# Reworked start of the last batch's drain: attention-output evacuation split across engines, and bias-first accumulation of the output projection

A Trainium2 kernel in raw Bass, reviewed for correctness before it was run.

## The reference

~~~python
import numpy as np
import jax
import jax.numpy as jnp
def _softmax(x, axis=-1):
    return jax.nn.softmax(x, axis=axis)
def _gelu(x):
    return jax.nn.gelu(x, approximate=True)
def _silu(x):
    return jax.nn.silu(x)
def _sigmoid(x):
    return jax.nn.sigmoid(x)
def _layernorm(x, axis=-1, eps=1e-05):
    m = jnp.mean(x, axis=axis, keepdims=True)
    v = jnp.var(x, axis=axis, keepdims=True)
    return (x - m) / jnp.sqrt(v + eps)
def _scatter_add(tgt, idx, src, axis=0):
    return tgt.at[idx].add(src)
def _segment_sum(src, seg, n):
    return jax.ops.segment_sum(src, seg, n)
kernel_name = 'mk_sandwich_d1_jaxref_r8_a7edcb'
def setup_inputs(seed: int=0):
    np.random.seed(seed)
    _w = jnp.asarray
    def _L0_attn_setup():
        import math
        import jax, jax.numpy as jnp
        import numpy as np
        B, T, E, H, L = (2, 256, 128, 16, 128)
        key = jax.random.key(seed)
        ks = jax.random.split(key, 11)
        w = lambda k, shape: jax.random.normal(k, shape, jnp.float32) * 0.02
        return {'x': jax.random.normal(ks[0], (B, T, E), jnp.float32), 'Wq': w(ks[1], (E, E)), 'bq': jnp.zeros((E,), jnp.float32), 'Wk': w(ks[2], (E, E)), 'bk': jnp.zeros((E,), jnp.float32), 'Wv': w(ks[3], (E, E)), 'bv': jnp.zeros((E,), jnp.float32), 'Wl': w(ks[4], (E, L)), 'bl': jnp.zeros((L,), jnp.float32), 'Wo': w(ks[5], (L, E)), 'bo': jnp.zeros((E,), jnp.float32)}
    _L0_attn_in = _L0_attn_setup()
    def _L0_ffn_setup():
        import jax, jax.numpy as jnp
        import numpy as np
        DIM = 128
        def _reference_tuple_inner(x, W_r, W_k, W_v, mu_r, mu_k):
            B, T, C = x.shape
            x_prev = jnp.concatenate([jnp.zeros((B, 1, C), x.dtype), x[:, :-1, :]], axis=1)
            xr = mu_r * x + (1.0 - mu_r) * x_prev
            xk = mu_k * x + (1.0 - mu_k) * x_prev
            r = jax.nn.sigmoid(jnp.einsum('btc,dc->btd', xr, W_r))
            k = jnp.einsum('btc,dc->btd', xk, W_k)
            k_act = jnp.square(jax.nn.relu(k))
            out = r * jnp.einsum('btc,dc->btd', k_act, W_v)
            new_state = x[:, -1, :]
            return (out, new_state)
        key = jax.random.key(seed)
        ks = jax.random.split(key, 6)
        B, T, C = (8, 256, DIM)
        x = jax.random.normal(ks[0], (B, T, C), dtype=jnp.float32)
        s = 1.0 / np.sqrt(C)
        W_r = jax.random.uniform(ks[1], (C, C), jnp.float32, -s, s)
        W_k = jax.random.uniform(ks[2], (C, C), jnp.float32, -s, s)
        W_v = jax.random.uniform(ks[3], (C, C), jnp.float32, -s, s)
        mu_r = jax.random.uniform(ks[4], (C,), jnp.float32)
        mu_k = jax.random.uniform(ks[5], (C,), jnp.float32)
        return {'x': x, 'W_r': W_r, 'W_k': W_k, 'W_v': W_v, 'mu_r': mu_r, 'mu_k': mu_k}
    _L0_ffn_in = _L0_ffn_setup()
    _d = {'L0_attn_x': _L0_attn_in['x'], 'L0_attn_Wq': _L0_attn_in['Wq'], 'L0_attn_bq': _L0_attn_in['bq'], 'L0_attn_Wk': _L0_attn_in['Wk'], 'L0_attn_bk': _L0_attn_in['bk'], 'L0_attn_Wv': _L0_attn_in['Wv'], 'L0_attn_bv': _L0_attn_in['bv'], 'L0_attn_Wl': _L0_attn_in['Wl'], 'L0_attn_bl': _L0_attn_in['bl'], 'L0_attn_Wo': _L0_attn_in['Wo'], 'L0_attn_bo': _L0_attn_in['bo'], 'L0_ffn_W_r': _L0_ffn_in['W_r'], 'L0_ffn_W_k': _L0_ffn_in['W_k'], 'L0_ffn_W_v': _L0_ffn_in['W_v'], 'L0_ffn_mu_r': _L0_ffn_in['mu_r'], 'L0_ffn_mu_k': _L0_ffn_in['mu_k']}
    _x0 = _d['L0_attn_x']
    _d['L0_attn_x'] = jax.random.normal(jax.random.fold_in(jax.random.key(seed), 1), (4, 512, 128), dtype=_x0.dtype)
    del _x0
    return _d
def reference(L0_attn_x, L0_attn_Wq, L0_attn_bq, L0_attn_Wk, L0_attn_bk, L0_attn_Wv, L0_attn_bv, L0_attn_Wl, L0_attn_bl, L0_attn_Wo, L0_attn_bo, L0_ffn_W_r, L0_ffn_W_k, L0_ffn_W_v, L0_ffn_mu_r, L0_ffn_mu_k):
    def _L0_attn_ref(x, Wq, bq, Wk, bk, Wv, bv, Wl, bl, Wo, bo):
        import math
        import jax, jax.numpy as jnp
        import numpy as np
        B, T, E, H, L = (2, 256, 128, 16, 128)
        b, t, e = x.shape
        hd = e // H
        lhd = L // H
        scale = 1.0 / math.sqrt(hd)
        q = (x @ Wq + bq).reshape(b, t, H, hd).transpose(0, 2, 1, 3)
        k = ((x @ Wk + bk) @ Wl + bl).reshape(b, t, H, lhd).transpose(0, 2, 1, 3)
        v = ((x @ Wv + bv) @ Wl + bl).reshape(b, t, H, lhd).transpose(0, 2, 1, 3)
        attn = jax.nn.softmax(jnp.einsum('bhqd,bhkd->bhqk', q, k) * scale, axis=-1)
        out = jnp.einsum('bhqk,bhkd->bhqd', attn, v)
        out = out.transpose(0, 2, 1, 3).reshape(b, t, L)
        return out @ Wo + bo
    def _L0_ffn_ref(x, W_r, W_k, W_v, mu_r, mu_k):
        import jax, jax.numpy as jnp
        import numpy as np
        DIM = 128
        def _reference_tuple_inner(x, W_r, W_k, W_v, mu_r, mu_k):
            B, T, C = x.shape
            x_prev = jnp.concatenate([jnp.zeros((B, 1, C), x.dtype), x[:, :-1, :]], axis=1)
            xr = mu_r * x + (1.0 - mu_r) * x_prev
            xk = mu_k * x + (1.0 - mu_k) * x_prev
            r = jax.nn.sigmoid(jnp.einsum('btc,dc->btd', xr, W_r))
            k = jnp.einsum('btc,dc->btd', xk, W_k)
            k_act = jnp.square(jax.nn.relu(k))
            out = r * jnp.einsum('btc,dc->btd', k_act, W_v)
            new_state = x[:, -1, :]
            return (out, new_state)
        return _reference_tuple_inner(x, W_r, W_k, W_v, mu_r, mu_k)[0]
    x = L0_attn_x
    x = x + _layernorm(_L0_attn_ref(_layernorm(x, axis=-1), L0_attn_Wq, L0_attn_bq, L0_attn_Wk, L0_attn_bk, L0_attn_Wv, L0_attn_bv, L0_attn_Wl, L0_attn_bl, L0_attn_Wo, L0_attn_bo), axis=-1)
    x = x + _layernorm(_L0_ffn_ref(_layernorm(x, axis=-1), L0_ffn_W_r, L0_ffn_W_k, L0_ffn_W_v, L0_ffn_mu_r, L0_ffn_mu_k), axis=-1)
    return x
_drawn_inputs = setup_inputs
def setup_inputs(seed=0):
    import zlib
    import numpy as np
    out = dict(_drawn_inputs(seed))
    spreads = {'L0_attn_bq': (0.0, 2.0),
     'L0_attn_bk': (0.0, 2.0),
     'L0_attn_bv': (0.0, 0.1),
     'L0_attn_bl': (0.0, 0.1),
     'L0_attn_bo': (0.0, 0.1)}
    factors = {'L0_attn_Wq': 8.0, 'L0_attn_Wk': 8.0, 'L0_attn_Wv': 8.0}
    for name, (base, spread) in spreads.items():
        noise = np.random.default_rng([zlib.crc32(name.encode()), seed]).standard_normal(out[name].shape)
        drawn = base * np.exp(spread * noise) if base else spread * noise
        out[name] = jnp.asarray(drawn.astype(out[name].dtype))
    for name, factor in factors.items():
        out[name] = (out[name] * factor).astype(out[name].dtype)
    return out
~~~

## The kernel before

This version passed the check below.

Parts that the change does not touch are left out, as marked.

~~~python
import concourse.bass as bass
from concourse import mybir
from contextlib import ExitStack
def sandwich_kernel(nc, x, Wq, bq, Wk, bk, Wv, bv, Wl, bl, Wo, bo, W_r, W_k, W_v, mu_r, mu_k, out):
    fp32 = mybir.dt.float32
    bf16 = mybir.dt.bfloat16
    u32 = mybir.dt.uint32
    ALU = mybir.AluOpType
    ACT = mybir.ActivationFunctionType
    AX = mybir.AxisListType
    ds = bass.ds
    NB, T, E = x.shape
    H = 16
    D = E // H
    P = 128
    NT = T // P
    GH = 4
    NG = H // GH
    BLK = NG * NT
    LEAD = 6
    PARTS = 3
    ROWS = PARTS * PARTS * D
    KEXP = ROWS + PARTS
    PAD = 64
    QUAD = 32
    SCALE = float(D) ** -0.5
    EPS = 1e-5
    MINUS_ONES = 0xBF80BF80
    ctx = ExitStack()
    with ctx:
        def sb(name, shape, dt=fp32):
            return ctx.enter_context(nc.sbuf_tensor(name, shape, dt))
        def pb(name, shape, dt=fp32):
            return ctx.enter_context(nc.psum_tensor(name, shape, dt))
        def sem(name):
            return ctx.enter_context(nc.semaphore(name))
        q_scr = nc.dram_tensor("q_scr", [NB, PARTS, D, H, T], bf16, kind="Internal").ap()
        k_scr = nc.dram_tensor("k_scr", [NB, PARTS, D, H, T], bf16, kind="Internal").ap()
# ... lines 39 to 41 left out
        WQ, WK, WV, WL, WO, WR, WKF, WVF = range(8)
        w_T = sb("w_T", [P, 5, E])
        T_WK, T_WV, T_WR, T_WKF, T_WVF = range(5)
        w_kl = sb("w_kl", [P, 2, E])
        vec = sb("vec", [P, 8])
        V_BQ, V_BK, V_BV, V_BL, V_MR, V_MK = range(6)
# ... lines 48 to 73 left out
        QS = [sb(f"QS{g}", [P, GH, T], bf16) for g in range(NG)]
        KS = [sb(f"KS{g}", [P, GH, T], bf16) for g in range(NG)]
# ... lines 76 to 78 left out
        MC = GH * NT
# ... lines 80 to 164 left out
        LW = 1 + PARTS
# ... lines 166 to 176 left out
        e_rdy = sem("e_rdy")
        pv_done = sem("pv_done")
        o_tak = sem("o_tak")
        on_rdy = sem("on_rdy")
# ... lines 181 to 184 left out
        y_rdy = sem("y_rdy")
        y_tak = sem("y_tak")
        y_st = sem("y_st")
        y_ve = sem("y_ve")
        y_rs = sem("y_rs")
        y_nm = sem("y_nm")
        y_nb = sem("y_nb")
        y_z = sem("y_z")
        x1_rdy = sem("x1_rdy")
        x1_st = sem("x1_st")
        x1_ve = sem("x1_ve")
        x1_rs = sem("x1_rs")
        x1_nm = sem("x1_nm")
        x1_nb = sem("x1_nb")
        x1_h = sem("x1_h")
        x1T_rdy = sem("x1T_rdy")
        x1T_tak = sem("x1T_tak")
        d_rdy = sem("d_rdy")
        xk_rdy = sem("xk_rdy")
        xr_rdy = sem("xr_rdy")
        kf_rdy = sem("kf_rdy")
        kf_tak = sem("kf_tak")
        ka_rdy = sem("ka_rdy")
        r_rdy = sem("r_rdy")
        r_tak = sem("r_tak")
        f_rdy = sem("f_rdy")
        f_tak = sem("f_tak")
        f_st = sem("f_st")
        f_ve = sem("f_ve")
        f_rs = sem("f_rs")
        f_nm = sem("f_nm")
        f_nb = sem("f_nb")
        f_z = sem("f_z")
        out_rdy = sem("out_rdy")
        out_wr = sem("out_wr")
        HALF = NT // 2
        z_w = sem("z_w")
        z_c = sem("z_c")
        z_o = sem("z_o")
        z_on = sem("z_on")
        z_rec = sem("z_rec")
        z_oq = sem("z_oq")
        z_oT = sem("z_oT")
        z_oTc = sem("z_oTc")
        z_yp = sem("z_yp")
        z_yst = sem("z_yst")
        z_yve = sem("z_yve")
        z_yrs = sem("z_yrs")
        z_x1 = sem("z_x1")
        z_1st = sem("z_1st")
        z_1ve = sem("z_1ve")
        z_1rs = sem("z_1rs")
        z_1h = sem("z_1h")
        z_xT = sem("z_xT")
        z_xs = sem("z_xs")
        z_r = sem("z_r")
        z_kf = sem("z_kf")
        z_er = sem("z_er")
        z_relu = sem("z_relu")
        z_ka = sem("z_ka")
        z_fp = sem("z_fp")
        z_f = sem("z_f")
        z_fst = sem("z_fst")
        z_fve = sem("z_fve")
        z_frs = sem("z_frs")
        z_fc = sem("z_fc")
        z_out = sem("z_out")
        z_wr = sem("z_wr")
        z_bank = {"on": (psA[:, 0, 0, :], psA[:, 0, 1, :]), "oT": (psA[:, 1, 0, :], psA[:, 1, 1, :]),
                  "y": (psB[:, 0, :], psB[:, 1, :]), "x1T": (psM[:, :], psO[:, :])}
        z_bank.update({"r": z_bank["on"], "kf": z_bank["oT"], "f": z_bank["y"]})
        def z_cols(u):
            return slice(HALF * P * u, HALF * P * (u + 1))
        def z_tiles(u):
            return range(HALF * u, HALF * (u + 1))
        JOBS = [("F", "on-1", on_tak, NG, 0), ("M", "m1", m_tak, NG, 2), ("F", "oT", oT_tak, 1, 0),
                ("F", "y", y_tak, 1, 0), ("N", "on0", on_tak, NG, 1), ("M", "m2", m_tak, NG, 3),
                ("F", "x1T", x1T_tak, 1, 0), ("N", "on1", on_tak, NG, 2), ("M", "m3", m_tak, NG, 4),
                ("F", "r", r_tak, 1, 0), ("F", "kf", kf_tak, 1, 0), ("F", "f", f_tak, 1, 0),
                ("L", "m4", m_tak, NG, 5), ("N", "on2", on_tak, NG, 3)]
        PE_AT = {"on-1": (2, 1), "m1": (2, 4), "oT": (3, 0), "y": (3, 3), "on0": (5, 1), "m2": (6, 2),
                 "x1T": (8, 4), "on1": (9, 1), "m3": (10, 3), "r": (10, 4), "kf": (11, 3),
                 "f": (13, 0), "m4": (14, 3), "on2": (15, 0)}
        ACT_AT = {"o-1": (1, 1), "m1": (3, 0), "oT": (3, 1), "o0": (5, 0), "m2": (7, 0), "x1T": (9, 0),
                  "o1": (9, 0), "m3": (10, 1), "r": (11, 0), "kf": (12, 0), "o2": (13, 0),
                  "m4": (15, 0)}
        DVE_AT = {"on-1": (2, 0), "y": (3, 1), "y_stats0": (3, 1), "y_stats1": (3, 1), "on0": (5, 1),
                  "x1_stats0": (6, 1), "x1_stats1": (6, 1), "xr": (9, 1), "on1": (9, 1), "xk": (10, 1),
                  "f": (13, 1),
                  "f_stats0": (13, 1), "on2": (15, 0), "f_stats1": (15, 1)}
        JOBS.sort(key=lambda j: PE_AT[j[1]])
        def job_before(b, job, first, last):
            have = [j for j in JOBS if not (first and j[0] == "F") and not (last and j[0] == "L")]
# ... lines 278 to 284 left out
        TAIL = BLK - LEAD
# ... lines 286 to 291 left out
        def _(sp):
# ... lines 293 to 313 left out
            def load_q(b, g):
                src = q_scr[ds(b, 1), :, :, GH * g:GH * (g + 1), :]
                sp.dma_start(QS[g][0:ROWS, :, :].rearrange("p h n -> p (h n)"),
                             src.rearrange("a i d h n -> (a i d) (h n)").unsqueeze(1)
                             .broadcast_to([PARTS * D, PARTS, GH * T])).then_inc(ld[g], 16)
            def load_k(b, g):
                src = k_scr[ds(b, 1), :, :, GH * g:GH * (g + 1), :]
# ... lines 321 to 354 left out
            def batch(b, first, last):
                for g in range(NG):
                    if g < NG - 1 or not last:
                        put_maxima(b * NG + (g + 1), (g + 1) % NG)
                    if not last:
                        sp.wait_ge(b_rdy, b * (BLK * GH) + GH * NT * (g + 1))
                        load_q(b + 1, g)
                        load_k(b + 1, g)
# ... lines 363 to 368 left out
            for u in range(2):
                sp.wait_ge(z_out, u + 1)
                sp.dma_start(out[NB - 1, z_cols(u), :].rearrange("(t p) c -> p t c", p=P),
                             out_sb[:, HALF * u:HALF * (u + 1), :]).then_inc(z_wr, 16)
            sp.wait_ge(out_wr, 16 * (NB - 1))
            sp.wait_ge(z_wr, 16 * 2)
        @block.gpsimd
        def _(pool):
# ... lines 377 to 387 left out
            link(last)
            def copy(dst, src, free):
                return nc.gpsimd.tensor_tensor(dst, src, one[:, :].broadcast_to([P, free]), ALU.mult)
            def rstd_x(b):
# ... lines 392 to 417 left out
            def v_group(b, g, first):
                if not first:
                    pool.wait_ge(pv_done, b * BLK + (NT * (g + 1) - BLK))
                v = v_st[:, ds(b, 1), :].rearrange("p a (t h d) -> p (a t) h d", t=NT, h=H)
                nc.gpsimd.tensor_tensor(Vg[:, g, :, :, 0:D], v[:, :, GH * g:GH * (g + 1), :],
                                        one[:, :].unsqueeze(2).unsqueeze(3).broadcast_to([P, NT, GH, D]),
                                        ALU.mult).then_inc(vg_rdy, 1)
            def split_maxima(n, g):
# ... lines 426 to 428 left out
                m, r = mx[:, g % 2, :], mr[:, g % 2, :]
                copy(mm[:, 0:MC], m, MC).then_inc(m_p0, 1)
                pool.wait_ge(m_p0, n + 1)
                nc.gpsimd.tensor_tensor(r, m, mm[:, 0:MC], ALU.subtract).then_inc(m_r1, 1)
                pool.wait_ge(m_r1, n + 1)
                copy(mm[:, MC:2 * MC], r, MC).then_inc(m_p1, 1)
                pool.wait_ge(m_p1, n + 1)
                nc.gpsimd.tensor_tensor(mm[:, 2 * MC:3 * MC], r, mm[:, MC:2 * MC],
# ... lines 437 to 523 left out
            def z_rstd(u, stats, mv, ve, rs, v_sem, r_sem):
                h = slice(HALF * u, HALF * (u + 1))
                pool.wait_ge(stats, 2 * HALF * (u + 1))
                nc.gpsimd.tensor_tensor(ve[:, h], mv[:, h, 1], eps[:, h], ALU.add).then_inc(v_sem, 1)
                pool.wait_ge(v_sem, u + 1)
# ... lines 529 to 540 left out
        def _(act):
            for i, w in ((WO, Wo), (WR, W_r), (WKF, W_k), (WVF, W_v)):
                act.dma_start(w_in[:, i, :], w[:, :]).then_inc(s_w[i], 16)
            act.wait_ge(s_wt, 5)
            nc.scalar.copy(w_T[:, 0:4, :].rearrange("p a n -> p (a n)"), psA[:, 0, 0, :])\
                .then_inc(s_wtc, 1)
            nc.scalar.activation(w_T[:, T_WVF, :], psA[:, 0, 1, 0:E], ACT.Identity,
                                 scale=0.5).then_inc(s_wtc, 1)
            def take_xT(b):
                act.wait_ge(xT_rdy, b + 1)
                if b >= 2:
                    act.wait_ge(v_rdy, b - 1)
                nc.scalar.copy(xhT[:, b % 2, :], psB[:, 0, :]).then_inc(xT_tak, 1)
            def take_parts(b, ps, full, parts, bias, ready, r1, taken, written):
                act.wait_ge(ready, b + 1)
                if b >= 1:
                    act.wait_ge(r1, b)
                if b >= 2:
                    act.wait_ge(written[b - 2], 16 * PARTS)
                nc.scalar.activation(full[:, :], ps[:, :], ACT.Identity, bias=bias).then_inc(taken, 1)
                nc.scalar.activation(parts[:, b % 2, 0, :], ps[:, :], ACT.Identity,
# ... lines 562 to 566 left out
            def second_part(b, rest, parts, r1, p1):
                act.wait_ge(r1, b + 1)
                nc.scalar.copy(parts[:, b % 2, 1, :], rest[:, :]).then_inc(p1, 1)
            def take_v(b):
                act.wait_ge(v_rdy, b + 1)
                nc.scalar.copy(v_st[:, b, :], psB[:, 1, :]).then_inc(v_tak, 1)
            take_xT(0)
            act.wait_ge(s_wkl, 2)
            nc.scalar.copy(w_kl[:, :, :].rearrange("p a n -> p (a n)"), psA[:, 1, 0, 0:2 * E])\
                .then_inc(s_wklc, 1)
            act.wait_ge(s_vec, 16 * 7)
            take_q(0)
            act.wait_ge(s_bklc, 2)
            take_k(0)
            take_v(0)
            def take_maxima(n, bank=psM_b):
                act.wait_ge(m_rdy, n + 1)
                if later(n):
                    act.wait_ge(m_in, n * 16)
                nc.scalar.copy(mmT[:, :], bank[0:PARTS * MC, 0:P]).then_inc(m_tak, 1)
            act.wait_ge(s_bo, 1)
            for t in range(NT):
                last = nc.scalar.copy(bout[:, t, :], psA[:, 1, 1, 0:E])
# ... lines 590 to 602 left out
            def take_o(n):
                act.wait_ge(pv_done, (n + 1) * NT)
                if later(n):
                    act.wait_ge(on_rdy, n)
                nc.scalar.copy(o_sb[:, :], psO[:, :]).then_inc(o_tak, 1)
            def take_oT(e):
                act.wait_ge(oT_rdy, e + 1)
                nc.scalar.copy(oT[:, :], psM[:, :]).then_inc(oT_tak, 1)
            def take_x1T(e):
                act.wait_ge(x1T_rdy, e + 1)
                nc.scalar.copy(xs[:, 1:1 + T], psM[:, :]).then_inc(x1T_tak, 1)
            def take_kf(e):
                act.wait_ge(kf_rdy, e + 1)
                nc.scalar.activation(krelu[:, :], psM[:, :], ACT.Relu).then_inc(kf_tak, 1)
            def take_r(e):
                act.wait_ge(r_rdy, e + 1)
                nc.scalar.activation(er[:, :], psM[:, :], ACT.Tanh, scale=0.5).then_inc(r_tak, 1)
            def exponentials(b, n, i, last):
                act.wait_ge(b_rdy, b * (BLK * GH) + (n * GH + i + 1))
                if n >= 2 or later(b):
                    act.wait_ge(pv_done, b * BLK + (n - 1))
                nc.scalar.activation(pT[:, n % 2, i, :], score_bank(n, i, last), ACT.Exp,
                                     scale=SCALE).then_inc(e_rdy, 1)
            def batch(b, first, last):
                for n in range(BLK):
                    take_results(b, n, 0, first, last)
                    exponentials(b, n, 0, last)
                    exponentials(b, n, 1, last)
                    take_results(b, n, 1, first, last)
                    exponentials(b, n, 2, last)
                    exponentials(b, n, 3, last)
            def take_results(b, n, half, first, last):
                here = [name for name in ACT_AT if ACT_AT[name] == (n, half)]
                for g in range(-1, NG - 1):
                    if f"o{g}" in here and not (g < 0 and first):
                        take_o(b * NG + g)
                for g in range(1, NG + 1):
                    if f"m{g}" in here and not (g == NG and last):
                        take_maxima(b * NG + g)
                if first:
                    return
                if "oT" in here:
                    take_oT(b - 1)
                if "x1T" in here:
                    take_x1T(b - 1)
                if "r" in here:
                    take_r(b - 1)
                if "kf" in here:
                    take_kf(b - 1)
            batch(0, True, False)
            with act.Fori(1, NB - 1) as i:
                batch(i, False, False)
            batch(NB - 1, False, True)
            for u in range(2):
                act.wait_ge(z_oT, u + 1)
                nc.scalar.copy(oT[:, z_cols(u)], z_bank["oT"][u][:, z_cols(u)]).then_inc(z_oTc, 1)
            def z_take_x1T(u):
                act.wait_ge(z_xT, u + 1)
                nc.scalar.copy(xs[:, 1 + HALF * P * u:1 + HALF * P * (u + 1)],
                               z_bank["x1T"][u][:, z_cols(u)]).then_inc(z_xs, 1)
            def z_take_r(u):
                act.wait_ge(z_r, u + 1)
                nc.scalar.activation(er[:, z_cols(u)], z_bank["r"][u][:, z_cols(u)], ACT.Tanh,
                                     scale=0.5).then_inc(z_er, 1)
            def z_take_k(u):
                act.wait_ge(z_kf, u + 1)
                nc.scalar.activation(krelu[:, z_cols(u)], z_bank["kf"][u][:, z_cols(u)],
                                     ACT.Relu).then_inc(z_relu, 1)
            z_take_x1T(0)
            z_take_r(0)
            z_take_x1T(1)
            z_take_k(0)
            z_take_r(1)
            z_take_k(1)
            for u in range(2):
                act.wait_ge(z_fst, 2 * HALF * (u + 1))
                for t in z_tiles(u):
                    last = nc.scalar.activation(zf[:, t, :], f_sb[:, t, :], ACT.Identity, scale=-1.0,
                                                bias=mv_f[:, t, 0:1])
                last.then_inc(z_fc, 1)
        @block.vector
        def _(dve):
            def tile_stats(src, st, s, tiles):
                for t in tiles:
                    nc.vector.bn_stats(st[:, t, :], src(t)).then_inc(s[0], 1)
            def stats(src, st, mv, s, left=range(NT)):
                tile_stats(src, st, s, left)
                dve.wait_ge(s[0], s[1] * (2 * NT) + NT)
                nc.vector.memset(idle[:, :], 0.0)
                for t in range(NT):
                    nc.vector.bn_aggr(mv[:, t, :], st[:, t, :]).then_inc(s[0], 1)
            def x_stats(b):
                dve.wait_ge(s_xin[b], 16)
                stats(lambda t: x_all[:, b, E * t:E * (t + 1)], st_x[:, b, :, :], mv_x[:, b, :, :], (x_st, b))
            def x_normalise(b):
                dve.wait_ge(x_rs, b + 1)
# ... lines 699 to 723 left out
            dve.wait_ge(s_bklc, 2)
            nc.vector.tensor_copy(bvl_wide[:, :], b_kl[:, 1:2].broadcast_to([P, P])).then_inc(s_wide, 1)
            split_first(kf, kr, kp, k_tak, k_r1, k_p1, k_p2)
            x_normalise(1)
# ... lines 728 to 798 left out
            def last_weights():
# ... lines 800 to 805 left out
                for i in range(2):
                    nc.vector.bn_stats(st_w[:, i, :], rows[i]).then_inc(z_c, 1)
                dve.wait_ge(z_w, 3)
                for i, w in enumerate((T_WR, T_WKF)):
                    nc.vector.tensor_tensor(w_mix[:, 2 * i + 1, :], w_T[:, w, :], w_mix[:, 2 * i, :],
                                            ALU.subtract).then_inc(z_w, 1)
                dve.wait_ge(z_c, 2)
                for i in range(2):
                    nc.vector.bn_aggr(mv_w[:, i, :], st_w[:, i, :]).then_inc(z_c, 1)
                dve.wait_ge(z_c, 4)
                for i in range(2):
                    nc.vector.tensor_scalar(w_cen[:, i, :], rows[i], mv_w[:, i, 0:1], None,
                                            ALU.subtract).then_inc(z_c, 1)
            def after_maxima(b, n, u, first):
                here = [name for name in DVE_AT if DVE_AT[name] == (n, u)]
# ... lines 821 to 839 left out
                for half in range(2):
                    if f"f_stats{half}" in here:
                        f_stats(e, half == 0)
            batch(0, True, False)
            with dve.Fori(1, NB - 1) as i:
                batch(i, False, False)
            batch(NB - 1, False, True)
            e = NB - 1
            def z_normalise(u):
                dve.wait_ge(z_on, u + 1)
                h = slice(HALF * u, HALF * (u + 1))
                o = z_bank["on"][u][:, z_cols(u)].rearrange("p (t h c) -> p t h c", t=HALF, h=GH)
                nc.vector.reciprocal(rsum[:, h, :], o[:, :, :, D]).then_inc(z_rec, 1)
                dve.wait_ge(z_rec, u + 1)
                nc.vector.tensor_tensor(oq[:, h, GH * (NG - 1):H, :], o[:, :, :, 0:D],
                                        rsum[:, h, :].unsqueeze(3).broadcast_to([P, HALF, GH, D]),
                                        ALU.mult).then_inc(z_oq, 1)
            def z_stats(u, src, st, mv, s):
                for t in z_tiles(u):
                    nc.vector.bn_stats(st[:, t, :], src(t)).then_inc(s, 1)
                dve.wait_ge(s, 2 * HALF * u + HALF)
                for t in z_tiles(u):
                    nc.vector.bn_aggr(mv[:, t, :], st[:, t, :]).then_inc(s, 1)
            def z_y(u):
                return lambda t: z_bank["y"][u][:, E * t:E * (t + 1)]
            def z_take_y(u):
                dve.wait_ge(z_yp, u + 1)
                z_stats(u, z_y(u), st_y, mv_y, z_yst)
            def z_scale_add(u, src, rs, other, dst, scales, done):
                dve.wait_ge(scales, u + 1)
                for t in z_tiles(u):
                    last = nc.vector.scalar_tensor_tensor(out=dst[:, t, :], in0=src(t),
                                                          scalar=rs[:, t:t + 1], in1=other(t),
                                                          op0=ALU.mult, op1=ALU.add)
                last.then_inc(done, 1)
            def z_take_x1(u):
                z_scale_add(u, z_y(u), rs_y, lambda t: x_all[:, e, E * t:E * (t + 1)], x1, z_yrs, z_x1)
                dve.wait_ge(z_x1, u + 1)
                z_stats(u, lambda t: x1[:, t, :], st_1, mv_1, z_1st)
            def z_write(u):
                dve.wait_ge(z_fc, u + 1)
                z_scale_add(u, lambda t: zf[:, t, :], rs_f, lambda t: x1[:, t, :], out_sb, z_frs, z_out)
            def z_normalise_x1(u):
                dve.wait_ge(z_1rs, u + 1)
                for t in z_tiles(u):
                    last = nc.vector.tensor_scalar(x1h[:, t, :], x1[:, t, :], mv_1[:, t, 0:1],
                                                   rs_1[:, t:t + 1], ALU.subtract, ALU.mult)
                last.then_inc(z_1h, 1)
            def z_take_f(u):
                dve.wait_ge(z_fp, u + 1)
                dve.wait_ge(z_er, u + 1)
                h = slice(HALF * u, HALF * (u + 1))
                nc.vector.scalar_tensor_tensor(out=f_sb[:, h, :].rearrange("p t c -> p (t c)"),
                                               in0=er[:, z_cols(u)], scalar=one[:, :],
                                               in1=z_bank["f"][u][:, z_cols(u)],
                                               op0=ALU.add, op1=ALU.mult).then_inc(z_f, 1)
                dve.wait_ge(z_f, u + 1)
                z_stats(u, lambda t: f_sb[:, t, :], st_f, mv_f, z_fst)
            dve.wait_ge(pv_done, NB * BLK)
            for u in range(2):
                nc.vector.tensor_copy(o_sb[:, z_cols(u)], psO[:, z_cols(u)]).then_inc(z_o, 1)
            z_normalise(0)
            z_normalise(1)
            for step in (z_take_y, z_take_x1, z_normalise_x1):
                step(0)
                step(1)
            z_take_f(0)
            z_take_f(1)
            dve.wait_ge(out_wr, 16 * (NB - 1))
            z_write(0)
            z_write(1)
        @block.tensor
        def _(pe):
            def keep_warm(count):
                for _ in range(count):
                    nc.tensor.matmul(psA[:, 1, 0, :], warm[:, 0:P], warm[:, :], start=True, stop=True)
            pe.wait_ge(s_warm, 1)
            keep_warm(9)
            pe.wait_ge(s_ident, 1)
            for j, i in ((T_WK, WK), (T_WV, WV), (T_WR, WR), (T_WKF, WKF), (T_WVF, WVF)):
                pe.wait_ge(s_w[i], 16)
                nc.tensor.transpose(psA[:, 0, j // 4, E * (j % 4):E * (j % 4 + 1)], w_in[:, i, :],
                                    ident[:, :]).then_inc(s_wt, 1)
            def product_by_tile(lhs, rhs, ready):
                for t in range(NT):
                    last = nc.tensor.matmul(psM[:, E * t:E * (t + 1)], lhs[:, P * t:P * (t + 1)], rhs,
                                            start=True, stop=True)
                last.then_inc(ready, 1)
            def transposes(src, ready):
                for t in range(NT):
                    last = nc.tensor.transpose(psM[:, P * t:P * (t + 1)], src(t), ident[:, :])
                last.then_inc(ready, 1)
            def job_xT(e):
                pe.wait_ge(x_h, e + 1)
                for t in range(NT):
                    last = nc.tensor.transpose(psB[:, 0, P * t:P * (t + 1)], xh[:, e, t, :], ident[:, :])
                last.then_inc(xT_rdy, 1)
            def job_q(e):
                pe.wait_ge(xT_tak, e + 1)
                if e:
                    pe.wait_ge(q_tak, 2 * e)
                nc.tensor.matmul(psO[:, :], w_in[:, WQ, :], xhT[:, e % 2, :], start=True, stop=True)\
                    .then_inc(q_rdy, 1)
            def job_k(e):
                if e:
                    pe.wait_ge(k_tak, 2 * e)
                nc.tensor.matmul(psM[:, :], w_kl[:, 0, :], xhT[:, e % 2, :], start=True, stop=True)\
                    .then_inc(k_rdy, 1)
            def job_v(e):
                if e:
                    pe.wait_ge(v_tak, e)
                for t in range(NT):
                    last = nc.tensor.matmul(psB[:, 1, E * t:E * (t + 1)], xhT[:, e % 2, P * t:P * (t + 1)],
                                            w_kl[:, 1, :], start=True, stop=True)
                last.then_inc(v_rdy, 1)
            def job_m(n, bank=psM_b):
                pe.wait_ge(m_p2, n + 1)
                nc.tensor.transpose(bank[:, 0:P], mm[:, :], ident_b[:, :]).then_inc(m_rdy, 1)
            def job_on(n):
                pe.wait_ge(o_tak, n + 1)
                transposes(lambda t: o_sb[:, P * t:P * (t + 1)], on_rdy)
            def job_oT(e):
                pe.wait_ge(on_tak, (e + 1) * NG)
                transposes(lambda t: oq[:, t, :, :].rearrange("p h d -> p (h d)"), oT_rdy)
            def job_y(e):
                pe.wait_ge(oT_tak, e + 1)
                product_by_tile(oT, w_in[:, WO, :], y_rdy)
            def job_x1T(e):
                pe.wait_ge(x1_h, e + 1)
# ... lines 969 to 976 left out
            def job_f(e):
                pe.wait_ge(ka_rdy, e + 1)
                product_by_tile(kact, w_T[:, T_WVF, :], f_rdy)
            def scores_for_maxima(e, a, g, h, u, j, free=False):
                if u == 0 and j == 0 and h == 0:
                    pe.wait_ge(ld[g], (e + 1) * (16 * LW))
# ... lines 983 to 989 left out
            def scores_for_exponentials(b, n, i, later_tile, last):
# ... lines 991 to 993 left out
                if last and n >= TAIL and i >= 2 and n == TAIL:
                    if i == 2:
                        pe.wait_ge(a_max, 2 * BLK * NB)
                elif last and (n > TAIL or n == TAIL and i >= 2):
                    pe.wait_ge(e_rdy, b * (BLK * GH) + (n * GH + i - 3))
                elif later_tile:
                    pe.wait_ge(e_rdy, b * (BLK * GH) + (n * GH + i - 1))
                nc.tensor.matmul(score_bank(n, i, last), KS[g][0:KEXP, i, P * t:P * (t + 1)],
                                 QS[g][0:KEXP, i, :], start=True, stop=True).then_inc(b_rdy, 1)
            def times_v(b, n, later_group):
                g, t = n // NT % NG, n % NT
                if t == 0:
                    pe.wait_ge(vg_rdy, b * NG + (n // NT + 1))
                    if later_group:
                        pe.wait_ge(o_tak, b * NG + n // NT)
                pe.wait_ge(e_rdy, b * (BLK * GH) + GH * (n + 1))
                for i in range(GH):
                    last = nc.tensor.matmul(psO[QUAD * i:QUAD * (i + 1), :], Vg[:, g, t, i, :],
                                            pT[:, n % 2, i, :], start=(t == 0), stop=(t == NT - 1))
                last.then_inc(pv_done, 1)
            job_xT(0)
            pe.wait_ge(s_wtc, 2)
            pe.wait_ge(s_w[WL], 16)
            for j in range(2):
                nc.tensor.matmul(psA[:, 1, 0, E * j:E * (j + 1)], w_T[:, T_WK + j, :], w_in[:, WL, :],
                                 start=True, stop=True).then_inc(s_wkl, 1)
            job_q(0)
            pe.wait_ge(s_vec, 16 * 7)
            for j in range(2):
                nc.tensor.matmul(psA[:, 1, 1, j:j + 1], w_in[:, WL, :], vec[:, V_BK + j:V_BK + j + 1],
                                 start=True, stop=True).then_inc(s_bkl, 1)
            pe.wait_ge(s_wklc, 1)
            job_k(0)
# ... lines 1027 to 1031 left out
            nc.tensor.matmul(psA[:, 1, 1, 0:E], ones_row[:, :], bo_row[:, :], start=False,
                             stop=True).then_inc(s_bo, 1)
            keep_warm(8)
            job_xT(1)
            job_q(1)
            job_k(1)
            LEAD_JOBS = {(0, 0): (("xT", 2), ("v", 1),),
# ... lines 1039 to 1057 left out
            def batch(b, first, last):
# ... lines 1059 to 1064 left out
                def run_job(name):
# ... lines 1066 to 1069 left out
                    else:
                        {"oT": job_oT, "y": job_y, "x1T": job_x1T, "r": job_r, "kf": job_kf,
                         "f": job_f}[name](b - 1)
                for n in range(BLK):
                    ahead = n + LEAD
                    def for_maxima(u, j):
                        if ahead < BLK or not last:
                            scores_for_maxima(b + ahead // BLK, b * BLK + ahead, ahead // GH % NG,
                                              ahead % GH, u, j)
                    def for_exponentials(i):
                        scores_for_exponentials(b, n, i, i > 1 or n > 0 or not first, last)
                    for_exponentials(0)
                    for_maxima(0, 0)
                    for_exponentials(1)
                    for_maxima(0, 1)
                    jobs(n, 0)
                    for_maxima(1, 0)
                    jobs(n, 1)
                    for_exponentials(2)
                    for_maxima(1, 1)
                    jobs(n, 2)
                    for_exponentials(3)
                    if first and n == 0:
                        pe.wait_ge(k_tak, 2 * NB)
                        pe.wait_ge(q_tak, 2 * NB)
                    jobs(n, 3)
                    if n or not first:
                        times_v_before(b, n, first)
                    jobs(n, 4)
            def times_v_before(b, n, first):
                if n:
                    times_v(b, n - 1, n > 1 or not first)
                else:
                    times_v(b - 1, BLK - 1, True)
            batch(0, True, False)
            with pe.Fori(1, NB - 1) as i:
                batch(i, False, False)
            batch(NB - 1, False, True)
            e = NB - 1
            times_v(e, BLK - 1, True)
            def z_transposes(u, bank, src, ready):
                for t in z_tiles(u):
                    last = nc.tensor.transpose(z_bank[bank][u][:, P * t:P * (t + 1)], src(t), ident[:, :])
                last.then_inc(ready, 1)
            def z_product_by_tile(u, bank, *terms, ready):
                for t in z_tiles(u):
                    for i, (lhs, rhs) in enumerate(terms):
                        last = nc.tensor.matmul(z_bank[bank][u][:, E * t:E * (t + 1)], lhs(t), rhs,
                                                start=(i == 0), stop=(i == len(terms) - 1))
                last.then_inc(ready, 1)
            for u in range(2):
                pe.wait_ge(z_o, u + 1)
                z_transposes(u, "on", lambda t: o_sb[:, P * t:P * (t + 1)], z_on)
            for u in range(2):
                pe.wait_ge(z_oq, u + 1)
                z_transposes(u, "oT", lambda t: oq[:, t, :, :].rearrange("p h d -> p (h d)"), z_oT)
            pe.wait_ge(z_c, 6)
            for u in range(2):
                pe.wait_ge(z_oTc, u + 1)
                z_product_by_tile(u, "y", (lambda t: oT[:, P * t:P * (t + 1)], w_cen[:, 0, :]),
                                  (lambda t: ones_row[:, :], w_cen[0:1, 1, :]), ready=z_yp)
            keep_warm(19)
            def z_x1T(u):
                pe.wait_ge(z_1h, u + 1)
                z_transposes(u, "x1T", lambda t: x1h[:, t, :], z_xT)
            def z_product_r(u):
                pe.wait_ge(z_xs, u + 1)
                z_product_by_tile(u, "r", (lambda t: xs[:, 1 + P * t:1 + P * (t + 1)], w_mix[:, 0, :]),
                                  (lambda t: xs[:, P * t:P * (t + 1)], w_mix[:, 1, :]), ready=z_r)
            def z_product_k(u):
                for i in range(2):
                    c = HALF * P * u + (1 - i)
                    last = nc.tensor.matmul(z_bank["kf"][u][:, z_cols(u)], w_mix[:, 2 + i, :],
                                            xs[:, c:c + HALF * P], start=(i == 0), stop=(i == 1))
                last.then_inc(z_kf, 1)
            z_x1T(0)
            pe.wait_ge(z_w, 5)
            z_product_r(0)
            z_x1T(1)
            z_product_k(0)
            z_product_r(1)
            z_product_k(1)
            for u in range(2):
                pe.wait_ge(z_ka, u + 1)
                z_product_by_tile(u, "f", (lambda t: kact[:, P * t:P * (t + 1)], w_mix[:, 4, :]),
                                  ready=z_fp)
_INS = ["x", "Wq", "bq", "Wk", "bk", "Wv", "bv", "Wl", "bl", "Wo", "bo"]
_FFN = ["W_r", "W_k", "W_v", "mu_r", "mu_k"]
def kernel(**inputs):
    import numpy as _np
    import concourse.bacc as _bacc
    from concourse import mybir as _mybir
    from concourse.bass_utils import run_bass_kernel_spmd as _run
    nc = _bacc.Bacc("TRN2", target_bir_lowering=False, num_devices=1)
    arrays, args = {}, []
    for name in ["L0_attn_" + n for n in _INS] + ["L0_ffn_" + n for n in _FFN]:
        a = _np.ascontiguousarray(inputs[name])
        arrays[f"in_{name}_dram"] = a
        args.append(nc.dram_tensor(f"in_{name}_dram", a.shape, _mybir.dt.from_np(a.dtype),
                                   kind="ExternalInput").ap())
    shape = inputs["L0_attn_x"].shape
    args.append(nc.dram_tensor("out_dram", shape, _mybir.dt.float32, kind="ExternalOutput").ap())
# ... lines 1172 to 1175 left out
~~~

## The change

The change shortens the serial chain after the last attention block. ScalarE evacuates the second half of `psO` into `o_sb` while VectorE evacuates the first, with a new semaphore `z_oa` telling TensorE that the second half has landed. The centred bias row of the output projection is written into the y banks by one broadcast matmul per half, before `oT` is ready, and the per-tile products then accumulate on it. With more useful work in the gap, the warm-up filler drops from 19 to 15 matmuls.

~~~diff
--- before.py
+++ after.py
@@ -220,8 +220,9 @@
         HALF = NT // 2
         z_w = sem("z_w")
         z_c = sem("z_c")
         z_o = sem("z_o")
+        z_oa = sem("z_oa")
         z_on = sem("z_on")
         z_rec = sem("z_rec")
         z_oq = sem("z_oq")
         z_oT = sem("z_oT")
@@ -652,8 +653,10 @@
             batch(0, True, False)
             with act.Fori(1, NB - 1) as i:
                 batch(i, False, False)
             batch(NB - 1, False, True)
+            act.wait_ge(pv_done, NB * BLK)
+            nc.scalar.copy(o_sb[:, z_cols(1)], psO[:, z_cols(1)]).then_inc(z_oa, 1)
             for u in range(2):
                 act.wait_ge(z_oT, u + 1)
                 nc.scalar.copy(oT[:, z_cols(u)], z_bank["oT"][u][:, z_cols(u)]).then_inc(z_oTc, 1)
             def z_take_x1T(u):
@@ -895,10 +898,9 @@
                                                op0=ALU.add, op1=ALU.mult).then_inc(z_f, 1)
                 dve.wait_ge(z_f, u + 1)
                 z_stats(u, lambda t: f_sb[:, t, :], st_f, mv_f, z_fst)
             dve.wait_ge(pv_done, NB * BLK)
-            for u in range(2):
-                nc.vector.tensor_copy(o_sb[:, z_cols(u)], psO[:, z_cols(u)]).then_inc(z_o, 1)
+            nc.vector.tensor_copy(o_sb[:, z_cols(0)], psO[:, z_cols(0)]).then_inc(z_o, 1)
             z_normalise(0)
             z_normalise(1)
             for step in (z_take_y, z_take_x1, z_normalise_x1):
                 step(0)
@@ -1117,19 +1119,29 @@
                         last = nc.tensor.matmul(z_bank[bank][u][:, E * t:E * (t + 1)], lhs(t), rhs,
                                                 start=(i == 0), stop=(i == len(terms) - 1))
                 last.then_inc(ready, 1)
             for u in range(2):
-                pe.wait_ge(z_o, u + 1)
+                pe.wait_ge((z_o, z_oa)[u], 1)
                 z_transposes(u, "on", lambda t: o_sb[:, P * t:P * (t + 1)], z_on)
+            pe.wait_ge(z_c, 6)
+            def z_bias_y(u):
+                nc.tensor.matmul(z_bank["y"][u][:, z_cols(u)], ones_row[:, :],
+                                 w_cen[0:1, 1, :].unsqueeze(1).broadcast_to([1, HALF, E]),
+                                 start=True, stop=False)
+            def z_product_y(u):
+                for t in z_tiles(u):
+                    last = nc.tensor.matmul(z_bank["y"][u][:, E * t:E * (t + 1)],
+                                            oT[:, P * t:P * (t + 1)], w_cen[:, 0, :],
+                                            start=False, stop=True)
+                last.then_inc(z_yp, 1)
             for u in range(2):
                 pe.wait_ge(z_oq, u + 1)
                 z_transposes(u, "oT", lambda t: oq[:, t, :, :].rearrange("p h d -> p (h d)"), z_oT)
-            pe.wait_ge(z_c, 6)
+                z_bias_y(u)
             for u in range(2):
                 pe.wait_ge(z_oTc, u + 1)
-                z_product_by_tile(u, "y", (lambda t: oT[:, P * t:P * (t + 1)], w_cen[:, 0, :]),
-                                  (lambda t: ones_row[:, :], w_cen[0:1, 1, :]), ready=z_yp)
-            keep_warm(19)
+                z_product_y(u)
+            keep_warm(15)
             def z_x1T(u):
                 pe.wait_ge(z_1h, u + 1)
                 z_transposes(u, "x1T", lambda t: x1h[:, t, :], z_xT)
             def z_product_r(u):
~~~

## The check

The check is the build for the chip, then a run in the instruction-level simulator with its race detector on. The run must end, and the outputs must be finite and agree with the reference within bounds. The ways it can end:

A. it passes
B. a data race: two accesses to the same memory (SBUF, PSUM or DRAM) that nothing orders, a PSUM bank conflict among them
C. a semaphore race: a wait that different increments can meet, or an increment or clear that is not ordered with a wait and can change what the wait sees
D. deadlock or hang: instructions wait on each other for ever, whether the build finds the cycle, the simulator stops, or the run times out
E. NaN or inf turns up in an output or on the way
F. wrong values: finite, but they differ from the reference by more than the check allows
G. a read of memory that was never written or still holds another tile's data, or an access out of bounds
H. the build refuses the kernel: no space, an operand or instruction that the hardware rules do not allow, or a check of the builder such as low-precision accumulation
I. the chip stops the program with an error

## The review, before the run

**PSUM `psO`, the split evacuation (least trusted).** `psO` is read and written as `psO[:, :]` with T = 512 fp32 columns, which is 2 KiB per partition: exactly one bank.

- VectorE runs `dve.wait_ge(pv_done, NB * BLK)` and then reads `psO[:, z_cols(0)]`, columns 0–255.
- ScalarE runs `act.wait_ge(pv_done, NB * BLK)` and then reads `psO[:, z_cols(1)]`, columns 256–511.
- Both read all 128 partitions, so all four quadrants of the same bank.
- Both are released by the same final `pv_done` increment. No semaphore runs from one copy to the other: `z_o` and `z_oa` go only to TensorE.

The bytes are disjoint and both accesses are reads, so a byte-level race check would find nothing. The Trainium skill, "PSUM — Partial Sum Buffer", says more. Two different engines on one bank and quadrant collide even for a ScalarE read against a VectorE read, and even at disjoint columns.

The old code put both copies on VectorE, so this pairing did not exist. The rest of the drain gives each half `u` its own bank: `z_bank["on"]`, `["oT"]`, `["y"]` and `["x1T"]` are all pairs of banks. Here two engines share one.

**`o_sb`.** The earlier reader is the `on2` transposes on TensorE. They precede the last `times_v`, whose completion raises `pv_done`, so both writers come after it. TensorE then waits `(z_o, z_oa)[u]` for 1. Each semaphore is incremented once, and each wait covers the columns that the transposes read. Safe.

**Reuse of `psO` as x1T bank 1.** TensorE has already passed `z_o` >= 1 and `z_oa` >= 1 before `z_x1T(1)`, so both readers have finished. Safe.

**y banks `psB[:, u, :]`.** The bias matmul now writes earlier than before. The last `times_v` waits for `e_rdy` at its final count, so every exponential that may have read a `psB` score bank is finished. VectorE reads the bank only after `z_yp`, raised by the last product. Safe.

**Accumulation.** `z_bias_y` uses `start=True` over 256 columns. It clears the bank's bits, then writes and sets them on those columns. The two products use `start=False` on columns inside that range, so they add. No other `start=True` touches bank u in between, since the oT transposes write `psA[:, 1, u, :]`. The sum is the old one with its terms reordered. Safe.

**Bias operand.** `w_cen[0:1, 1, :].unsqueeze(1).broadcast_to([1, HALF, E])` has 2×128 free elements against a 256-column output. The contraction has one row on each side. A step of 0 in a moving operand is a plain element step. The remaining risk is a builder that wants equal ranks for operand and output; free sizes agree.

**`z_c`.** `last_weights` raises it 2 + 2 + 2 = 6. No call to it appears in VectorE's drain, so it runs inside the batch, and waiting earlier on TensorE cannot close a cycle.

**Deadlock.** ScalarE copies before it waits on `z_oT`. TensorE needs `z_o`, `z_oa`, then `z_oq`. VectorE needs `z_on`, raised by transposes that depend only on the two copies. There is no cycle.

**Counts.** `z_oTc` still reaches 2 and `z_yp` still rises once per half. `z_o` now reaches 1, and its only visible wait asks for 1.

**Filler.** `keep_warm(15)` writes `psA[:, 1, 0, :]` after TensorE has passed `z_oTc` >= 2, so ScalarE has finished reading that bank. Safe.

The main uncertainty is whether the detector counts two reads from different engines as a bank conflict. The hardware rule does, and nothing orders the pair.

Chances: A 0.28, B 0.60, C 0.01, D 0.01, E 0.01, F 0.02, G 0.01, H 0.05, I 0.01

Forecast: B

## The result

The version failed with a data race.

~~~text
PsumBankConflict: PSUM bank conflict (core 0): Activation READ(psO) and the earlier DVE READ(psO) both use PSUM bank 6, partitions 0-31, and nothing orders them: the earlier instruction is DVE instruction #325 and engine Activation is only synchronized with DVE instructions through #313. Two engines may not access one 2048-byte PSUM bank within the same 32-partition quadrant at the same time, reads included and whether or not their bytes overlap (here partitions 0-127 on DVE and 0-127 on Activation): the bank is one single-ported RAM per partition and the hardware does not arbitrate. On trn2 the NEFF runs to completion and NRT reports TRAINIUM_NC_ERROR_TYPE_PSUM_COLLISION (NRT_EXEC_COMPLETED_WITH_ERR, code 1004), a colliding read can return corrupted data and a colliding Activation or DVE write is mostly dropped; measured for every pairing of a PE write, an Activation read or write and a DVE read or write in one block, clean across quadrants and across banks. Order the two with a semaphore wait, or put them on different banks. (neuron-cc's scheduler fences such pairs, in a pass concourse does not run; Tile serializes the accesses to each PSUM bank.)
Prior Instruction I-2227 : DVE TensorCopy wait:S[pv_done]>=64 out=[dt.float32@o_sb_set:[[512, 128], [1, 256]]] in=[dt.float32@psO_set:[[512, 128], [1, 256]]]  update:S[z_o]++1
Current Instruction I-1619 : ACT TensorCopy wait:S[pv_done]>=64 out=[dt.float32@o_sb_set+256:[[512, 128], [1, 256]]] in=[dt.float32@psO_set+256:[[512, 128], [1, 256]]]  update:S[z_oa]++1
~~~

## The repair

A later version passed the same check. Against the failing version:

~~~diff
--- before.py
+++ after.py
@@ -215,19 +215,18 @@
         f_nm = sem("f_nm")
         f_nb = sem("f_nb")
         f_z = sem("f_z")
         out_rdy = sem("out_rdy")
         out_wr = sem("out_wr")
         HALF = NT // 2
         z_w = sem("z_w")
         z_c = sem("z_c")
         z_o = sem("z_o")
-        z_oa = sem("z_oa")
         z_on = sem("z_on")
         z_rec = sem("z_rec")
         z_oq = sem("z_oq")
         z_oT = sem("z_oT")
         z_oTc = sem("z_oTc")
         z_yp = sem("z_yp")
         z_yst = sem("z_yst")
         z_yve = sem("z_yve")
         z_yrs = sem("z_yrs")
@@ -648,20 +647,18 @@
                     take_x1T(b - 1)
                 if "r" in here:
                     take_r(b - 1)
                 if "kf" in here:
                     take_kf(b - 1)
             batch(0, True, False)
             with act.Fori(1, NB - 1) as i:
                 batch(i, False, False)
             batch(NB - 1, False, True)
-            act.wait_ge(pv_done, NB * BLK)
-            nc.scalar.copy(o_sb[:, z_cols(1)], psO[:, z_cols(1)]).then_inc(z_oa, 1)
             for u in range(2):
                 act.wait_ge(z_oT, u + 1)
                 nc.scalar.copy(oT[:, z_cols(u)], z_bank["oT"][u][:, z_cols(u)]).then_inc(z_oTc, 1)
             def z_take_x1T(u):
                 act.wait_ge(z_xT, u + 1)
                 nc.scalar.copy(xs[:, 1 + HALF * P * u:1 + HALF * P * (u + 1)],
                                z_bank["x1T"][u][:, z_cols(u)]).then_inc(z_xs, 1)
             def z_take_r(u):
                 act.wait_ge(z_r, u + 1)
@@ -893,19 +890,20 @@
                 dve.wait_ge(z_er, u + 1)
                 h = slice(HALF * u, HALF * (u + 1))
                 nc.vector.scalar_tensor_tensor(out=f_sb[:, h, :].rearrange("p t c -> p (t c)"),
                                                in0=er[:, z_cols(u)], scalar=one[:, :],
                                                in1=z_bank["f"][u][:, z_cols(u)],
                                                op0=ALU.add, op1=ALU.mult).then_inc(z_f, 1)
                 dve.wait_ge(z_f, u + 1)
                 z_stats(u, lambda t: f_sb[:, t, :], st_f, mv_f, z_fst)
             dve.wait_ge(pv_done, NB * BLK)
-            nc.vector.tensor_copy(o_sb[:, z_cols(0)], psO[:, z_cols(0)]).then_inc(z_o, 1)
+            for u in range(2):
+                nc.vector.tensor_copy(o_sb[:, z_cols(u)], psO[:, z_cols(u)]).then_inc(z_o, 1)
             z_normalise(0)
             z_normalise(1)
             for step in (z_take_y, z_take_x1, z_normalise_x1):
                 step(0)
                 step(1)
             z_take_f(0)
             z_take_f(1)
             dve.wait_ge(out_wr, 16 * (NB - 1))
             z_write(0)
@@ -1114,30 +1112,30 @@
                     last = nc.tensor.transpose(z_bank[bank][u][:, P * t:P * (t + 1)], src(t), ident[:, :])
                 last.then_inc(ready, 1)
             def z_product_by_tile(u, bank, *terms, ready):
                 for t in z_tiles(u):
                     for i, (lhs, rhs) in enumerate(terms):
                         last = nc.tensor.matmul(z_bank[bank][u][:, E * t:E * (t + 1)], lhs(t), rhs,
                                                 start=(i == 0), stop=(i == len(terms) - 1))
                 last.then_inc(ready, 1)
             for u in range(2):
-                pe.wait_ge((z_o, z_oa)[u], 1)
+                pe.wait_ge(z_o, u + 1)
                 z_transposes(u, "on", lambda t: o_sb[:, P * t:P * (t + 1)], z_on)
             pe.wait_ge(z_c, 6)
             def z_bias_y(u):
                 nc.tensor.matmul(z_bank["y"][u][:, z_cols(u)], ones_row[:, :],
                                  w_cen[0:1, 1, :].unsqueeze(1).broadcast_to([1, HALF, E]),
                                  start=True, stop=False)
             def z_product_y(u):
                 for t in z_tiles(u):
                     last = nc.tensor.matmul(z_bank["y"][u][:, E * t:E * (t + 1)],
                                             oT[:, P * t:P * (t + 1)], w_cen[:, 0, :],
-                                            start=False, stop=True)
+                                            start=False, stop=(t == z_tiles(u)[-1]))
                 last.then_inc(z_yp, 1)
             for u in range(2):
                 pe.wait_ge(z_oq, u + 1)
                 z_transposes(u, "oT", lambda t: oq[:, t, :, :].rearrange("p h d -> p (h d)"), z_oT)
                 z_bias_y(u)
             for u in range(2):
                 pe.wait_ge(z_oTc, u + 1)
                 z_product_y(u)
             keep_warm(15)
~~~

## Which parts matter

Each of these was run through the same check:

- only the part of the repair at lines 657 to 658 (from `act.wait_ge(pv_done, NB * BLK)`) of the failing version: deadlocked ("DeadlockException: Deadlock detected! / simulate(): machine quiescent with 45 timeline(s) still parked — deadlock: /   core 0 I-1619: parked on SemWait { wait: SyncWait { sync_type: semaphore, id: 217, ant_name: Some("z_oT"), wait_mode: sem_ge_imm, wait_value: Some(1), wait_reg: None }, receive_overhead_ns: 8 }")
- only the part of the repair at lines 902 to 902 (from `nc.vector.tensor_copy(o_sb[:, z_cols(0)], psO[:, z_cols(0)]).then_inc(`) of the failing version: failed with a data race, as before
- only the part of the repair at lines 1123 to 1123 (from `pe.wait_ge((z_o, z_oa)[u], 1)`) of the failing version: failed with a data race, as before
- only the part of the repair at lines 1134 to 1134 (from `start=False, stop=True)`) of the failing version: failed with a data race, as before
- the repair without its part at lines 224 to 224 (from `z_oa = sem("z_oa")`) of the failing version: passed the check
- the repair without its part at lines 902 to 902 (from `nc.vector.tensor_copy(o_sb[:, z_cols(0)], psO[:, z_cols(0)]).then_inc(`) of the failing version: deadlocked ("DeadlockException: Deadlock detected! / simulate(): machine quiescent with 45 timeline(s) still parked — deadlock: /   core 0 I-1619: parked on SemWait { wait: SyncWait { sync_type: semaphore, id: 216, ant_name: Some("z_oT"), wait_mode: sem_ge_imm, wait_value: Some(1), wait_reg: None }, receive_overhead_ns: 8 }")

## Why

**The fault.** `psO` is addressed as 512 fp32 columns, and the tool prints its row step as 512 elements, so it fills one 2048-byte bank, bank 6. The change makes two engines read it with no order between them:

- VectorE, after `dve.wait_ge(pv_done, NB * BLK)`: `nc.vector.tensor_copy(o_sb[:, z_cols(0)], psO[:, z_cols(0)])`, columns 0–255.
- ScalarE, after `act.wait_ge(pv_done, NB * BLK)`: `nc.scalar.copy(o_sb[:, z_cols(1)], psO[:, z_cols(1)])`, columns 256–511.

**How the message arises.** NB is 4 and BLK is 4 × 4 = 16, so both waits ask for `pv_done` >= 64, as both instruction dumps show. TensorE's last increment releases the two copies together. In the code shown, `z_o` and `z_oa` are waited on only by TensorE, so neither copier learns that the other has finished. The tool states this as Activation being synchronized with DVE through #313 while the VectorE copy is #325. Both copies span partitions 0–127, so they meet in every quadrant, and the message names the first. The bytes are disjoint and both accesses are reads, but the rule covers bank and quadrant.

**What the repair does.** Three parts belong together:

- Removing lines 657–658 takes away ScalarE's read of the bank.
- Line 902 gives VectorE both halves again, raising `z_o` to 2.
- Line 1123 makes TensorE wait on `z_o` at 1 and then 2.

This is a cure. One engine now evacuates the attention output from the bank, after the last attention write to it, and TensorE passes `z_o` >= 2 before it reuses the bank for `x1T` half 1.

**What the runs of parts show.**

- Only 657–658: deadlock. TensorE passes `z_o` for half 0, then stops at `z_oa` >= 1, which nothing raises any more. The oT transposes come later in TensorE's code, so `z_oT` stays at 0. ScalarE is parked on `z_oT` >= 1, as printed.
- Only 902, or only 1123: the race as before, because ScalarE's read remains.
- The repair without 902: deadlock. `z_o` reaches 1 and TensorE waits for 2 before the second `on` transposes, so `z_oT` is never raised.
- The repair without 224: it passed. Declaring the unused `z_oa` is harmless, so that deletion is tidying.

For the reported race, the parts that matter are 657–658, 902 and 1123 together. That set alone was not run, and no run shows whether the check also needs 1134.

**What is not settled.** Line 1134 changes `stop=True` to stop only on the last tile of a half. Alone it left the race. That cannot show whether the old flags would fail later, because in the failing run the y products depend through the second `on` transposes on the ScalarE copy that the message stops at. The repair without 1134 was not run. The rest of the bias-first accumulation, with its broadcast operand, stays in the passing version and is therefore not the fault.

## On a chip

It can do harm on a chip when the two reads overlap, which is likely since the same `pv_done` increment releases both. The Trainium skill's "PSUM — Partial Sum Buffer" reports that a ScalarE read against a VectorE read in one bank and quadrant was measured on trn2, disjoint columns included: the run ends with status 1004 and colliding readers mostly get wrong data. No run on hardware of this kernel is shown.

## The review in hindsight

The forecast was right in letter and cause. The deciding step was reading the split by bank instead of by byte: "`psO` is read and written as `psO[:, :]` with T = 512 fp32 columns, which is 2 KiB per partition: exactly one bank." It then checked that "No semaphore runs from one copy to the other", which is what the tool reported.

One gap lies in the paragraph on accumulation, which ends "The sum is the old one with its terms reordered. Safe." It followed `start` but not `stop`. The bias matmul opens one group over 256 columns, and each of the two products carries `stop=True`, so the first product is already marked as the last of the group. The repair changes that flag. The PSUM page says the last-matmul flag has no observable effect on hardware, but that does not settle the check, and no run shows whether the old flags would pass it, so the verdict was not shown. The flag still deserved a line of its own.

## What to carry to other kernels

When a PSUM evacuation is split between VectorE and ScalarE for speed, compute the bank and quadrant of each half before looking at its bytes: two unordered reads of disjoint columns in one bank and quadrant still conflict. Two engines released by the same semaphore are not ordered against each other by it; look for a wait in one that the other's instruction satisfies, or give each half its own bank. When work moves from one engine to another, move the increments and the waits with it: two of the partial repairs here ended in deadlock because TensorE waited for a count that nothing raised.
